# A change to a kernel

A Trainium2 kernel in raw Bass. Each change is traced through the code before it is run; then its result is given, and at the end why.

## The inputs

From the reference program:

~~~python
kernel_name = 'mk_seq_postln_d1_jaxref_r8_7db3f8'
_drawn_inputs = setup_inputs
def setup_inputs(seed: int=0):
    np.random.seed(seed)
    _w = jnp.asarray
    def _L0_attn_setup():
        import jax, jax.numpy as jnp
        import numpy as np
        N_HEADS = 16
        key = jax.random.key(seed)
        ks = jax.random.split(key, 8)
        B, T, D = (2, 256, 128)
        hd, rank = (D // N_HEADS, 32)
        std = 0.02
        inp = {'x': jax.random.normal(ks[0], (B, T, D), jnp.float32), 'Wq': jax.random.normal(ks[1], (D, D), jnp.float32) * std, 'bq': jnp.zeros((D,), jnp.float32), 'Wk': jax.random.normal(ks[2], (D, D), jnp.float32) * std, 'bk': jnp.zeros((D,), jnp.float32), 'Wv': jax.random.normal(ks[3], (D, D), jnp.float32) * std, 'bv': jnp.zeros((D,), jnp.float32), 'Wo': jax.random.normal(ks[4], (D, D), jnp.float32) * std, 'bo': jnp.zeros((D,), jnp.float32), 'U': jnp.linalg.qr(jax.random.normal(ks[5], (hd, rank), jnp.float32))[0], 'V': jnp.linalg.qr(jax.random.normal(ks[6], (hd, rank), jnp.float32))[0]}
        return inp
    _L0_attn_in = _L0_attn_setup()
    def _L0_ffn_setup():
        import jax, jax.numpy as jnp
        import numpy as np
        D_MODEL = 128
        NUM_EXPERTS = 8
        HIDDEN = 512
        TOP_K = 2
        key = jax.random.key(seed)
        ks = jax.random.split(key, 6)
        x = jax.random.normal(ks[0], (2, 128, D_MODEL), dtype=jnp.float32)
        gate_w = jax.random.normal(ks[1], (NUM_EXPERTS, D_MODEL), dtype=jnp.float32) * (1.0 / np.sqrt(D_MODEL))
        w1 = jax.random.normal(ks[2], (NUM_EXPERTS, HIDDEN, D_MODEL), dtype=jnp.float32) * (1.0 / np.sqrt(D_MODEL))
        b1 = jax.random.normal(ks[3], (NUM_EXPERTS, HIDDEN), dtype=jnp.float32) * 0.01
        w2 = jax.random.normal(ks[4], (NUM_EXPERTS, D_MODEL, HIDDEN), dtype=jnp.float32) * (1.0 / np.sqrt(HIDDEN))
        b2 = jax.random.normal(ks[5], (NUM_EXPERTS, D_MODEL), dtype=jnp.float32) * 0.01
        return {'x': x, 'gate_w': gate_w, 'w1': w1, 'b1': b1, 'w2': w2, 'b2': b2}
    _L0_ffn_in = _L0_ffn_setup()
    _d = {'L0_attn_x': _L0_attn_in['x'], 'L0_attn_Wq': _L0_attn_in['Wq'], 'L0_attn_bq': _L0_attn_in['bq'], 'L0_attn_Wk': _L0_attn_in['Wk'], 'L0_attn_bk': _L0_attn_in['bk'], 'L0_attn_Wv': _L0_attn_in['Wv'], 'L0_attn_bv': _L0_attn_in['bv'], 'L0_attn_Wo': _L0_attn_in['Wo'], 'L0_attn_bo': _L0_attn_in['bo'], 'L0_attn_U': _L0_attn_in['U'], 'L0_attn_V': _L0_attn_in['V'], 'L0_ffn_gate_w': _L0_ffn_in['gate_w'], 'L0_ffn_w1': _L0_ffn_in['w1'], 'L0_ffn_b1': _L0_ffn_in['b1'], 'L0_ffn_w2': _L0_ffn_in['w2'], 'L0_ffn_b2': _L0_ffn_in['b2']}
    _x0 = _d['L0_attn_x']
    _d['L0_attn_x'] = jax.random.normal(jax.random.fold_in(jax.random.key(seed), 1), (16, 512, 128), dtype=_x0.dtype)
    del _x0
    return _d
def setup_inputs(seed=0):
    import zlib
    import numpy as np
    out = dict(_drawn_inputs(seed))
    spreads = {'L0_attn_bq': (0.0, 0.8),
     'L0_attn_bk': (0.0, 0.8),
     'L0_attn_bv': (0.0, 0.1),
     'L0_attn_bo': (0.0, 0.1)}
    factors = {'L0_attn_Wq': 8.0,
     'L0_attn_Wk': 8.0,
     'L0_attn_Wv': 3.771,
     'L0_ffn_b1': 8.0,
     'L0_ffn_b2': 8.0}
    for name, (base, spread) in spreads.items():
        noise = np.random.default_rng([zlib.crc32(name.encode()), seed]).standard_normal(out[name].shape)
        drawn = base * np.exp(spread * noise) if base else spread * noise
        out[name] = jnp.asarray(drawn.astype(out[name].dtype))
    for name, factor in factors.items():
        out[name] = (out[name] * factor).astype(out[name].dtype)
    return out
~~~

## The kernel

This version passes the check below. Parts that the changes do not touch are left out, as marked.

~~~python
import concourse.bass as bass
from concourse import mybir
import struct
from contextlib import ExitStack
B, T, D = 16, 512, 128
H, R = 16, 8
E, HID = 8, 512
P = 128
QT = T // P
HB = HID // P
EPS = 1e-5
HG = 4
UNITS = H * QT
# ... lines 14 to 16 left out
MAX_ROW = 96
STACK = MAX_ROW + 3
P_RING = 16
AV_LAG = 7
CAP = B * T + P
TILES = 2 * B * T // P + E
ROW = D + 2
TOP_STEPS = 19
V_COLS = R + 1
Q_RUNS = ((0, 0, 3), (3, 0, 2), (5, 0, 1))
K_RUNS = ((0, 0, 3), (3, 1, 2), (5, 2, 1))
def av_schedule():
    at = {}
    for j in range(UNITS // 4):
        for half, off in enumerate((0, 2) if j % QT else (1, 3)):
            last, slot = divmod(4 * j + AV_LAG + off, UNITS)
            at.setdefault(slot, []).append((j, half, bool(last)))
# ... lines 34 to 50 left out
def is_first(b):
    return isinstance(b.i, int) and b.c == -2
def wait(engine, sem, value):
    if isinstance(value, int) and value <= 0:
        return
    engine.wait_ge(sem, value)
def build_layer(nc, x, wq, bq, wk, bk, wv, bv, wo, bo, u, v, gate_w, w1, b1, w2, b2, out):
# ... lines 58 to 64 left out
    x1_d = nc.dram_tensor("x1_d", (B * T, D), fp32, kind="Internal").ap()
    routed_d = nc.dram_tensor("routed_d", (E * CAP + P, ROW), fp32, kind="Internal").ap()
    y_d = nc.dram_tensor("y_d", (2 * B * T, D), fp32, kind="Internal").ap()
    i32 = mybir.dt.int32
    top = ExitStack()
    def sem(name):
        return top.enter_context(nc.semaphore(name))
    with top:
        def sb(name, shape, dt=fp32):
            return top.enter_context(nc.sbuf_tensor(name, shape, dt))
# ... lines 75 to 88 left out
        tile_no = sb("tile_no", [1, TILES])
        next_row_i = sb("next_row_i", [1, E], i32)
        tile_expert = sb("tile_expert", [1, TILES], i32)
        tile_row = sb("tile_row", [1, TILES], i32)
        W1, W2, B1, B2 = slice(0, HID), slice(HID, 2 * HID), slice(2 * HID, 2 * HID + HB), slice(2 * HID + HB, 2 * HID + HB + D)
        experts = sb("experts", [P, E, B2.stop])
        att = ExitStack()
        with att:
            def asb(name, shape, dt=fp32):
                return att.enter_context(nc.sbuf_tensor(name, shape, dt))
# ... lines 99 to 102 left out
            x_in = [asb(f"x_in{n}", [P, QT, D]) for n in range(2)]
            x_res = [asb(f"x_res{n}", [P, QT, D]) for n in range(2)]
            x_bo = asb("x_bo", [P, QT, D])
# ... lines 106 to 121 left out
            res = asb("res", [P, QT, D])
# ... lines 123 to 130 left out
            before = asb("before", [P, P], bf16)
# ... lines 132 to 154 left out
            b1_n = asb("b1_n", [E * HB, P])
            w1_n = probs[:, 0:P_RING // 2, :].rearrange("p n (h d) -> p (n h) d", d=D)
            w2_n = probs[:, P_RING // 2:P_RING, :]
            tile_no_i = asb("tile_no_i", [1, TILES], i32)
# ... lines 159 to 164 left out
            past, past_jump = (probs[0:1, n:n + 4, :].rearrange("p n t -> p (n t)")[:, 0:TILES * E].rearrange("p (t e) -> p t e", e=E) for n in (0, 4))
            table_f = asb("table_f", [1, 3, TILES])
# ... lines 167 to 177 left out
            st_ps = [att.enter_context(nc.psum_tensor(f"st_ps{n}", [P, T], fp32)) for n in range(2)]
            sm_ps = [att.enter_context(nc.psum_tensor(f"sm_ps{n}", [P, 2, T], fp32)) for n in range(2)]
            av_ps = att.enter_context(nc.psum_tensor("av_ps", [P, T], fp32))
            misc_ps = att.enter_context(nc.psum_tensor("misc_ps", [P, T], fp32))
# ... lines 182 to 196 left out
            with nc.Block() as block:
                @block.sync
                def _(sp):
# ... lines 200 to 205 left out
                    sp.dma_start(bo_b[:, :], bo.rearrange("(a n) -> a n", a=1).to_broadcast([P, D])).then_inc(bo_loaded, 16)
# ... lines 207 to 215 left out
                def _(pool):
# ... lines 217 to 246 left out
                    nc.gpsimd.iota(tile_no_i[:, :], pattern=[[1, TILES]], base=0, channel_multiplier=0).then_inc(place_ready, 1)
                @block.tensor
                def _(pe):
                    pe.wait_ge(const_ready, 3)
                    pe.wait_ge(vu_loaded, 32)
                    for n in range(2):
                        last = nc.tensor.matmul(misc_ps[:, n * R:(n + 1) * R], rep[:, :, :].rearrange("p h d -> p (h d)"),
                                                vu[:, n, :], start=True, stop=True)
                    last.then_inc(pe_setup, 1)
# ... lines 256 to 259 left out
                    nc.tensor.transpose(st_ps[1][:, E:E + E * HB], b1_n[:, :], ident[0:E * HB, 0:E * HB])
# ... lines 261 to 275 left out
                def _(dve):
# ... lines 277 to 280 left out
                    mask_h = head_mask[:, :].unsqueeze(1).to_broadcast([P, R, H])
                    mask_r = head_mask[:, :].unsqueeze(2).to_broadcast([P, H, R])
                    nc.vector.tensor_tensor(v_rh[:, :, :], vu_rep[:, 0, :].unsqueeze(2).to_broadcast([P, R, H]), mask_h, ALU.mult).then_inc(dve_setup, 1)
                    nc.vector.tensor_tensor(v_hr[:, :, :], vu_rep[:, 0, :].unsqueeze(1).to_broadcast([P, H, R]), mask_r, ALU.mult).then_inc(dve_setup, 1)
                    nc.vector.tensor_tensor(u_hr[:, :, :], vu_rep[:, 1, :].unsqueeze(1).to_broadcast([P, H, R]), mask_r, ALU.mult).then_inc(dve_setup, 1)
                    dve.wait_ge(b_loaded, 48)
                    nc.vector.tensor_copy(bv_wide[:, :], bcols[:, 2:3].to_broadcast([P, P])).then_inc(dve_setup, 1)
# ... lines 288 to 290 left out
                    nc.vector.tensor_copy(experts[:, :, B1], st_ps[1][:, E:E + E * HB].rearrange("p (e h) -> p e h", h=HB)).then_inc(dve_setup, 1)
# ... lines 292 to 307 left out
            names = ("xt_done q_done k_done v_done maxt_done yt_done ynt_done wo_done st_done sm_done av_done "
                     "xt_sb q_sb k_sb ynt_sb y_ready exp_done "
# ... lines 310 to 347 left out
            with nc.Block() as block:
                @block.tensor
                def _(pe):
                    def body(b, cur, nxt, proj, prev, prev2):
                        n1, n2, p1, p2 = b + 1, b + 2, b + -1, b + -2
                        def misc(s):
# ... lines 354 to 358 left out
                            if s == 7 and proj:
# ... lines 360 to 362 left out
                                for t in range(QT):
                                    last = nc.tensor.transpose(misc_ps[:, t * P:(t + 1) * P], x_in[n2.parity][:, t, :], ident[:, :])
                                last.then_inc(S["xt_done"], 1)
                            if s == 10 and proj:
                                pe.wait_ge(S["xt_sb"], n2.count(1, 1))
# ... lines 368 to 376 left out
                            if s == 19 and prev:
                                pe.wait_ge(S["yn_sb"], p1.count(HG, 4))
                                for t in range(QT):
                                    last = nc.tensor.transpose(misc_ps[:, t * P:(t + 1) * P], y_norm[:, t, :, :].rearrange("p h r -> p (h r)"), ident[:, :])
                                last.then_inc(S["ynt_done"], 1)
                            if s == 22 and prev:
                                pe.wait_ge(S["ynt_sb"], p1.count(1, 1))
                                for t in range(QT):
                                    last = nc.tensor.matmul(misc_ps[:, t * P:(t + 1) * P], y_t[:, t * P:(t + 1) * P], wo_t[:, :], start=True, stop=True)
                                last.then_inc(S["wo_done"], 1)
                            if s == 25 and prev2:
# ... lines 388 to 390 left out
                                for t in range(QT + 1):
                                    for k in range(t):
                                        last = nc.tensor.matmul(misc_ps[:, t * E:(t + 1) * E], ones[:, :], chosen_any[p2.parity][:, k, :],
# ... lines 394 to 397 left out
                                last.then_inc(S["rank_done"], 1)
# ... lines 399 to 403 left out
                            if s == 33 and nxt:
                                wait(pe, S["yn_sb"], b.count(HG, 1) if cur else 0)
                                wait(pe, S["k_sb"], n2.count(1, 1) if proj else 0)
                                wait(pe, S["xt_sb"], n1.count(1, 1))
                                for t in range(QT):
                                    last = nc.tensor.matmul(misc_ps[:, t * P:(t + 1) * P], x_t[n1.parity][:, t * P:(t + 1) * P], wv_t[:, :], start=True, stop=True)
                                last.then_inc(S["v_done"], 1)
# ... lines 411 to 418 left out
                            if s == 47 and prev:
# ... lines 420 to 422 left out
                                for t in range(QT):
                                    last = nc.tensor.transpose(misc_ps[:, t * P:(t + 1) * P], rows[p1.parity][0][:, t, 0:D], ident[:, :])
                                last.then_inc(S["x1t_done"], 1)
                            if s == 51 and prev:
                                pe.wait_ge(S["x1t_sb"], p1.count(1, 1))
                                for t in range(QT):
                                    last = nc.tensor.matmul(misc_ps[:, t * E:(t + 1) * E], x1_t[:, t * P:(t + 1) * P], gate_t[:, :], start=True, stop=True)
                                last.then_inc(S["logits_done"], 1)
# ... lines 431 to 434 left out
                        def y_transpose(n, hg):
                            pe.wait_ge(S["y_ready"], n.count(HG, hg + 1))
                            for t in range(QT):
                                last = nc.tensor.transpose(misc_ps[:, t * P:(t + 1) * P], y_sb[hg % 2][:, t * P:(t + 1) * P], ident[:, :])
                            last.then_inc(S["yt_done"], 1)
                        def av(n, j, half):
# ... lines 441 to 448 left out
                            for g in range(HG):
                                last = nc.tensor.matmul(av_ps[32 * g:32 * g + V_COLS, queries], v_one[n.parity][:, kb, HG * hg + g, :],
                                                        probs[:, (4 * j + g) % P_RING, queries], start=(kb == 0 and half == 0), stop=(kb == QT - 1 and half == 1),
                                                        tile_position=(0, 32 * g))
                            if half == 1:
                                last.then_inc(S["av_done"], 1)
                        idle_scores = nxt and not cur
                        if not idle_scores and isinstance(b.i, int) and b.c == 0:
                            pe.wait_ge(experts_copied, 2 * E)
                        def transpose_expert(e):
# ... lines 459 to 461 left out
                            for h in range(HB):
                                nc.tensor.transpose(st_ps[0][:, h * P:(h + 1) * P], w1_n[:, e * HB + h, :], ident[:, :])
                                last = nc.tensor.transpose(st_ps[1][:, h * P:(h + 1) * P], w2_n[:, e, h * P:(h + 1) * P], ident[:, :])
                            last.then_inc(experts_ps, 1)
                        for s in range(UNITS):
# ... lines 467 to 477 left out
                            if nxt:
# ... lines 479 to 483 left out
                                last = nc.tensor.matmul(sm_ps[(s // 2) % 2][:, s % 2, :], q_stack[n1.parity][0:MAX_ROW, h, g * P:(g + 1) * P],
                                                        k_stack[n1.parity][0:MAX_ROW, h, :], start=True, stop=True)
                                if s % 2 == 1:
                                    last.then_inc(S["sm_done"], 1)
# ... lines 488 to 492 left out
                def _(act):
                    def body(b, cur, nxt, proj, prev, prev2):
# ... lines 495 to 499 left out
                        def copy_expert(e):
                            act.wait_ge(experts_ps, e + 1)
                            nc.scalar.activation(experts[:, e, W1], st_ps[0][:, :], ACT.Copy).then_inc(experts_copied, 1)
                            nc.scalar.activation(experts[:, e, W2], st_ps[1][:, :], ACT.Copy).then_inc(experts_copied, 1)
                        for s in range(UNITS):
# ... lines 505 to 508 left out
                            if s == 8 and proj:
                                act.wait_ge(S["xt_done"], n2.count(1, 1))
                                wait(act, S["v_done"], b.count(1, 1))
                                nc.scalar.activation(x_t[n2.parity][:, :], misc_ps[:, :], ACT.Copy).then_inc(S["xt_sb"], 1)
# ... lines 513 to 524 left out
                            if s == 60 and prev:
                                act.wait_ge(S["x1_ready"], p1.count(QT, QT))
                                nc.scalar.activation(rows[p1.parity][1][:, :, 0:D], rows[p1.parity][0][:, :, 0:D], ACT.Copy).then_inc(S["copied"], 1)
# ... lines 528 to 543 left out
                def _(dve):
                    def body(b, cur, nxt, proj, prev, prev2):
# ... lines 546 to 550 left out
                        def y_normalise(n, hg):
# ... lines 552 to 556 left out
                            nc.vector.tensor_tensor(y_norm[:, :, HG * hg:HG * hg + HG, :], ps[:, :, :, 0:R],
                                                    inv_sum[:, hg, :, :].unsqueeze(3).to_broadcast([P, QT, HG, R]), ALU.mult).then_inc(S["yn_sb"], 1)
# ... lines 559 to 569 left out
                        def scale_out(n):
# ... lines 571 to 573 left out
                            for t in range(QT):
                                nc.vector.tensor_scalar(rows[n.parity][0][:, t, 0:D], res[:, t, :], mean_var[:, t, 0:1], rstd[:, t:t + 1],
                                                        ALU.subtract, ALU.mult).then_inc(S["x1_ready"], 1)
                        def choose(n, k):
                            lg = misc_ps[:, 0:QT * E].rearrange("p (t e) -> p t e", e=E)
                            wide = lambda t: t[:, :].unsqueeze(2).to_broadcast([P, QT, E])
# ... lines 580 to 614 left out
                            elif k in (18, 19):
                                step = nc.vector.tensor_tensor(rw[k - 18][:, :, D], best[k - 18][:, :], pair_inv[:, :], ALU.mult)
# ... lines 617 to 621 left out
                        def route(n, k):
# ... lines 623 to 630 left out
                            if k == 0:
                                step = nc.vector.tensor_tensor(slot[:, :, :], before_tile, next_row[:, :].unsqueeze(1).to_broadcast([P, QT, E]), ALU.add)
# ... lines 633 to 640 left out
                            elif k == 7:
                                for w in range(2):
                                    step = nc.vector.tensor_copy(rw[w][:, :, D + 1].bitcast(i32), place_f[:, w, :])
# ... lines 644 to 650 left out
                        for s in range(UNITS):
# ... lines 652 to 670 left out
                            if s == 34 and nxt:
                                dve.wait_ge(S["v_done"], n1.count(1, 1))
                                wait(dve, S["av_done"], b.count(16, 0))
                                nc.vector.tensor_tensor(v_one[n1.parity][:, :, :, 0:R], misc_ps[:, :].rearrange("p (t h r) -> p t h r", t=QT, h=H),
                                                        bv_b[:, :].rearrange("p (h r) -> p h r", h=H).unsqueeze(1).to_broadcast([P, QT, H, R]),
# ... lines 676 to 708 left out
                    step(8, nc.vector.tensor_tensor(past[:, :, :], last_tile[:, :].unsqueeze(1).to_broadcast([1, TILES, E]),
                                                    tile_no[:, :].unsqueeze(2).to_broadcast([1, TILES, E]), ALU.is_le))
                    step(9, nc.vector.tensor_reduce(table_f[:, 0, :], past[:, :, :], AX.X, ALU.add))
                    step(10, nc.vector.tensor_scalar(tile_expert[:, :], table_f[:, 0, :], float(E - 1), None, ALU.min))
                    step(11, nc.vector.tensor_tensor(past_jump[:, :, :], past[:, :, :], jump[:, :].unsqueeze(1).to_broadcast([1, TILES, E]), ALU.mult))
# ... lines 714 to 717 left out
                def _(pool):
                    def body(b, cur, nxt, proj, prev, prev2):
# ... lines 720 to 728 left out
                        if prev:
                            pool.wait_ge(xres_loaded[p1.parity], p1.count_parity(16, 16))
                            wait(pool, S["res_ready"], p1.count(1, 0))
                            nc.gpsimd.tensor_tensor(x_bo[:, :, :], x_res[p1.parity][:, :, :], bo_b[:, :].unsqueeze(1).to_broadcast([P, QT, D]),
# ... lines 733 to 749 left out
                        if prev2:
                            for w in range(2):
                                for t in range(QT):
                                    nc.gpsimd.indirect_dma_start(
                                        routed_d, bass.IndirectOffsetOnAxis(ap=slot_i[p2.parity][:, w, t:t + 1], axis=0),
                                        rows[p2.parity][w][:, t, :], None).then_inc(scattered[p2.parity], 16)
                    for k, (clear, n) in enumerate(((clear_q, 0), (ones_k, 0), (clear_q, 1), (ones_k, 1))):
                        clear(nc.gpsimd, n).then_inc(cleared_pool, 1)
                        pool.wait_ge(cleared_pool, k + 1)
                    schedule(pool, body)
                @block.sync
                def _(sp):
                    def body(b, cur, nxt, proj, prev, prev2):
                        n1, n2, p1, p2 = b + 1, b + 2, b + -1, b + -2
                        row_of = {n: sp.snap(n.row()) if not isinstance(n.i, int) else n.row() for n in (n2, b, p1)}
                        def tokens(dram, n):
                            return dram[bass.ds(row_of[n], T), :].rearrange("(t p) d -> p t d", p=P)
                        def max_rows(n, half):
                            sp.wait_ge(S["maxsplit_done"], n.count(2, half + 1))
                            for part in range(3):
                                sp.dma_start(q_stack[n.parity][MAX_ROW + part:MAX_ROW + part + 1, half * H // 2:(half + 1) * H // 2, :].rearrange("a h (t p) -> a (h t) p", p=P),
                                             max_parts[half][:, part, :]).then_inc(maxrow_loaded[half], 16)
                        def stacks(n, hg):
                            heads = slice(HG * hg, HG * hg + HG)
                            for slot, part, count in K_RUNS:
                                source = k_parts_d[n.parity][part * R:(part + 1) * R, heads, :].rearrange("(c r) h t -> c r h t", c=1)
                                sp.dma_start(k_stack[n.parity][slot * R:(slot + count) * R, heads, :],
                                             source.to_broadcast([count, R, HG, T])).then_inc(stack_loaded[hg], 16)
                            for slot, part, count in Q_RUNS:
                                sp.dma_start(q_stack[n.parity][slot * R:(slot + count) * R, heads, :],
                                             q_parts_d[n.parity][part * R:(part + count) * R, heads, :]).then_inc(stack_loaded[hg], 16)
                        if is_first(b):
                            sp.wait_ge(cleared, 1)
                            sp.wait_ge(cleared_pool, 2)
                        if is_first(p1):
                            sp.wait_ge(cleared, 2)
                            sp.wait_ge(cleared_pool, 4)
                        if proj and not is_first(b) and not is_first(p1):
                            wait(sp, S["xt_done"], b.count(1, 1))
                            sp.dma_start(x_in[n2.parity][:, :, :], tokens(x_rows, n2)).then_inc(x_loaded[n2.parity], 16)
                        if nxt:
                            wait(sp, S["sm_done"], b.count(32, 32))
                            stacks(n1, HG - 1)
                        if cur:
                            wait(sp, S["xbo_ready"], p1.count(1, 0))
                            sp.dma_start(x_res[b.parity][:, :, :], tokens(x_rows, b)).then_inc(xres_loaded[b.parity], 16)
                            max_rows(b, 1)
                        if proj:
                            for parts_d, parts, done in ((q_parts_d, q_parts, 1), (k_parts_d, k_parts, 2)):
                                sp.wait_ge(S["split_done"], n2.count(2, done))
                                sp.dma_start(parts_d[n2.parity].rearrange("(s r) h t -> s (r h) t", r=R).rearrange("s p t -> p s t"),
                                             parts[:, :, :]).then_inc(S["parts_stored"], 16)
                        if prev:
                            sp.wait_ge(S["x1_ready"], p1.count(QT, QT))
                            sp.dma_start(tokens(x1_d, p1), rows[p1.parity][0][:, :, 0:D]).then_inc(x1_stored[p1.parity], 16)
                        if nxt:
                            max_rows(n1, 0)
                        if proj:
                            sp.wait_ge(S["parts_stored"], n2.count(32, 32))
                            stacks(n2, 0)
                            stacks(n2, 1)
                            wait(sp, S["sm_done"], n1.count(32, 24))
                            stacks(n2, 2)
                        if is_first(b):
                            sp.dma_start(w1_n, w1.rearrange("e (h p) d -> p (e h) d", p=P)).then_inc(experts_loaded, 16)
                            sp.dma_start(w2_n, w2.rearrange("e d h -> d e h")).then_inc(experts_loaded, 16)
                            sp.dma_start(experts[:, :, B2], b2.rearrange("(a e) d -> a e d", a=1).to_broadcast([P, E, D])).then_inc(b2_loaded, 16)
                    schedule(sp, body)
                    sp.wait_ge(b2_loaded, 16)
                    sp.wait_ge(table_step, 1)
                    for e in range(E):
                        end = sp.value_load(next_row_i[0:1, e:e + 1], min_val=e * CAP, max_val=e * CAP + B * T)
                        sp.dma_start(routed_d[bass.ds(end, P), :], pad_rows[:, :]).then_inc(pads_stored, 16)
                    sp.wait_ge(pads_stored, 16 + 16 * E)
                    for n in range(2):
                        sp.wait_ge(x1_stored[n], 16 * (B // 2))
                        sp.wait_ge(scattered[n], B // 2 * 8 * 16)
        moe, fin = ExitStack(), ExitStack()
        x1_sb = fin.enter_context(nc.sbuf_tensor("x1_sb", [P, B, QT, D], fp32))
        x1_back = sem("x1_back")
        with moe:
# ... lines 831 to 839 stand in the diff
            y_out = [msb(f"y_out{n}", [P, D]) for n in range(RING)]
            up_ps = [moe.enter_context(nc.psum_tensor(f"up_ps{n}", [P, HID], fp32)) for n in range(4)]
            down_ps = [moe.enter_context(nc.psum_tensor(f"down_ps{n}", [P, D], fp32)) for n in range(2)]
            xt_ps = [moe.enter_context(nc.psum_tensor(f"xt_ps{n}", [P, P], fp32)) for n in range(2)]
            names = "xt_done xt_out w_copied up_done biased relu_out down_done y_bias_done y_done"
            M = {n: sem("moe_" + n) for n in names.split()}
            rows_loaded = [sem(f"rows_loaded{n}") for n in range(RING)]
            y_scattered = [sem(f"y_scattered{n}") for n in range(RING)]
            def loop_tiles(engine, step):
                for u in range(RING):
                    step(0, u)
                with engine.Fori(1, TILES // RING - 1) as i:
                    for u in range(RING):
                        step(i, u)
                for u in range(RING):
                    step(TILES // RING - 1, u)
            def before_last(i, u):
                return (i, u - 2) if u >= 2 else (i - 1, u + RING - 2)
            with nc.Block() as block:
                @block.sync
                def _(sp):
                    def load(i, u):
                        row = sp.value_load(tile_row[0:1, bass.ds(i * RING + u, 1)], min_val=0, max_val=E * CAP)
                        wait(sp, y_scattered[u], i * 16)
                        sp.dma_start(x_rows_sb[u][:, :], routed_d[bass.ds(row, P), :]).then_inc(rows_loaded[u], 16)
                        if isinstance(i, int) and i:
                            per_tile = B // RING
                            for b in range(u * per_tile, (u + 1) * per_tile):
                                sp.dma_start(x1_sb[:, b, :, :], x1_d[b * T:(b + 1) * T, :].rearrange("(t p) d -> p t d", p=P)).then_inc(x1_back, 16)
                    loop_tiles(sp, load)
                    for n in range(RING):
                        sp.wait_ge(y_scattered[n], 16 * (TILES // RING))
                @block.tensor
# ... lines 873 to 894 stand in the diff
                        pi, pu = before_last(i, u)
                        ni, nu = (i, u + 1) if u < RING - 1 else (i + 1, 0)
                        has_last = not (isinstance(i, int) and i == 0 and u < 2)
                        has_next = not (isinstance(i, int) and i == TILES // RING - 1 and u == RING - 1)
                        if has_next:
                            x_transpose(ni, nu)
                        up(i, u)
                        if has_last:
                            down(pi, pu)
                    x_transpose(0, 0)
                    loop_tiles(pe, step)
                    for u in (RING - 2, RING - 1):
                        down(TILES // RING - 1, u)
                @block.scalar
# ... lines 909 to 935 stand in the diff
                        ni, nu = (i, u + 1) if u < RING - 1 else (i + 1, 0)
                        has_last = not (isinstance(i, int) and i == 0 and u < 2)
                        has_next = not (isinstance(i, int) and i == TILES // RING - 1 and u == RING - 1)
# ... lines 939 to 947 stand in the diff
                    x_out(0, 0)
                    loop_tiles(dve, step)
                    for u in (RING - 2, RING - 1):
                        y(TILES // RING - 1, u)
                @block.gpsimd
                def _(pool):
                    def weight(i, u):
                        pool.wait_ge(M["y_bias_done"], i * RING + (u + 1))
                        wait(pool, y_scattered[u], i * 16)
                        wait(pool, M["y_done"], i * RING + u)
                        nc.gpsimd.tensor_tensor(y_out[u][:, :], y_bias[u % 2][:, :], x_rows_sb[u][:, D:D + 1].to_broadcast([P, D]),
                                                ALU.mult).then_inc(M["y_done"], 1)
                    def scatter(u):
                        nc.gpsimd.indirect_dma_start(y_d, bass.IndirectOffsetOnAxis(ap=x_rows_sb[u][:, D + 1:D + 2].bitcast(i32), axis=0),
                                                     y_out[u][:, :], None, bounds_check=2 * B * T - 1, oob_is_err=False).then_inc(y_scattered[u], 16)
                    def step(i, u):
                        weight(i, u)
                        if not (isinstance(i, int) and i == 0 and u == 0):
                            scatter((u - 1) % RING)
                    loop_tiles(pool, step)
                    pool.wait_ge(M["y_done"], TILES)
                    scatter(RING - 1)
        with fin:
            def fsb(name, shape, dt=fp32):
                return fin.enter_context(nc.sbuf_tensor(name, shape, dt))
            y_in = [[fsb(f"y_in{n}_{w}", [P, QT, D]) for w in range(2)] for n in range(4)]
            f_sum = [fsb(f"f_sum{n}", [P, QT, D]) for n in range(2)]
            f_res = [fsb(f"f_res{n}", [P, QT, D]) for n in range(4)]
            f_stats = fsb("f_stats", [P, QT, 6])
            f_mv = [fsb(f"f_mv{n}", [P, QT, 2]) for n in range(2)]
            f_ve = [fsb(f"f_ve{n}", [P, QT]) for n in range(2)]
            f_rstd = [fsb(f"f_rstd{n}", [P, QT]) for n in range(2)]
            f_shift = [fsb(f"f_shift{n}", [P, QT]) for n in range(2)]
            f_out = [fsb(f"f_out{n}", [P, QT, D]) for n in range(4)]
            F = {n: sem("fin_" + n) for n in "sum res stats mv ve rstd shift out".split()}
            f_loaded = [sem(f"f_loaded{n}") for n in range(4)]
            f_stored = [sem(f"f_stored{n}") for n in range(4)]
            def loop_batches(engine, step):
                for u in range(4):
                    step(0, u)
                with engine.Fori(1, B // 4 - 1) as i:
                    for u in range(4):
                        step(i, u)
                for u in range(4):
                    step(B // 4 - 1, u)
            def last_batch(i, u):
                if u:
                    return i, u - 1
                return None if isinstance(i, int) and i == 0 else (i - 1, 3)
            def batch_rows(dram, first, engine):
                if not isinstance(first, int):
                    first = engine.snap(first)
                return dram[bass.ds(first, T), :].rearrange("(t p) d -> p t d", p=P)
            with nc.Block() as block:
                @block.sync
                def _(sp):
                    def load(i, u):
                        sources = [batch_rows(y_d, (i * 4 + u) * T + w * B * T, sp) for w in range(2)]
                        wait(sp, F["sum"], i * 4 + (u - 3))
                        for w in range(2):
                            sp.dma_start(y_in[u][w][:, :, :], sources[w]).then_inc(f_loaded[u], 16)
                    loop_batches(sp, load)
                @block.gpsimd
                def _(pool):
                    def rstd_of(i, u):
                        pool.wait_ge(F["mv"], (i * 4 + (u + 1)) * QT)
                        nc.gpsimd.tensor_tensor(f_ve[u % 2][:, :], f_mv[u % 2][:, :, 1], eps_t[:, :], ALU.add).then_inc(F["ve"], 1)
                        pool.wait_ge(F["ve"], i * 4 + (u + 1))
                        wait(pool, F["out"], (i * 4 + (u - 1)) * QT)
                        nc.gpsimd.tensor_tensor(f_rstd[u % 2][:, :], f_ve[u % 2][:, :], neg_half[:, :], ALU.pow).then_inc(F["rstd"], 1)
                    def step(i, u):
                        pool.wait_ge(f_loaded[u], i * 32 + 32)
                        wait(pool, F["res"], i * 4 + (u - 1))
                        nc.gpsimd.tensor_tensor(f_sum[u % 2][:, :, :], y_in[u][0][:, :, :], y_in[u][1][:, :, :], ALU.add).then_inc(F["sum"], 1)
                        if last_batch(i, u):
                            rstd_of(*last_batch(i, u))
                    loop_batches(pool, step)
                    rstd_of(B // 4 - 1, 3)
                @block.vector
                def _(dve):
# ... lines 1028 to 1033 left out
                    def step(i, u):
                        dve.wait_ge(F["sum"], i * 4 + (u + 1))
                        wait(dve, F["out"], (i * 4 + (u - 3)) * QT)
                        rows = x1_sb[:, bass.ds(i * 4 + u, 1), :, :].rearrange("p b t d -> p (b t) d")
# ... lines 1038 to 1072 left out
def kernel(**inputs):
# ... lines 1074 to 1082 left out
    args.append(nc.dram_tensor("out", (B, T, D), mybir.dt.float32, kind="ExternalOutput").ap())
    build_layer(nc, *args)
    return run_bass_kernel_spmd(nc, [arrays], core_ids=[0]).results[0]["out"]
~~~

## The check

Each version is built for the chip and then run in the instruction-level simulator with its race detector on. The run must end, and the outputs must be finite and agree with the reference within bounds. A version can fail by a data race, a semaphore race, a deadlock, NaN or inf, wrong values, a read of memory that it has not written, or a refusal by the build. The simulator fills memory that was never written with NaN and refuses most reads of bytes that still belong to an earlier tile. The race detector takes semaphore waits and drains, with what follows from them, as order. Queue order serves between TensorE's matmuls and transposes, except in the row-tile case below; on another engine it does not order a compute instruction's write after an earlier compute instruction's read, whatever the distance. It also counts as data races, when nothing orders them, two engines on one PSUM bank and 32-partition quadrant, reads included; two matmuls from different row tiles of one tiling mode into one bank and quadrant; and two Pool instructions in which different Q7 cores both read or both write the same 16 partitions, the cores being counted from each operand's start partition. A wait on an engine's compute instruction covers its earlier compute instructions. Most reads of SBUF or PSUM bytes last written under another tensor's name are refused, padding included.

## Change 1, to the kernel above

~~~diff
--- before.py
+++ after.py
@@ -831,9 +831,10 @@
             def msb(name, shape, dt=fp32):
                 return moe.enter_context(nc.sbuf_tensor(name, shape, dt))
             RING = 8
+            W_AHEAD = 3
             x_rows_sb = [msb(f"x_rows_sb{n}", [P, ROW]) for n in range(RING)]
             xt_sb = [msb(f"xt_sb{n}", [P, P]) for n in range(2)]
-            w_cur = [msb(f"w_cur{n}", [P, B2.stop]) for n in range(4)]
+            w_cur = [msb(f"w_cur{n}", [P, B2.stop]) for n in range(RING)]
             hidden = [msb(f"hidden{n}", [P, HB, P]) for n in range(4)]
             hidden_r = [msb(f"hidden_r{n}", [P, HB, P]) for n in range(4)]
             y_bias = [msb(f"y_bias{n}", [P, D]) for n in range(2)]
@@ -873,22 +874,20 @@
                 def _(pe):
                     def x_transpose(i, u):
                         pe.wait_ge(rows_loaded[u], i * 16 + 16)
-                        wait(pe, M["xt_out"], i * RING + (u - 1))
                         nc.tensor.transpose(xt_ps[u % 2][:, :], x_rows_sb[u][:, 0:D], ident[:, :]).then_inc(M["xt_done"], 1)
                     def up(i, u):
                         pe.wait_ge(M["xt_out"], i * RING + (u + 1))
-                        pe.wait_ge(M["w_copied"], i * RING + (u + 1))
-                        wait(pe, M["biased"], i * RING + (u - 3))
+                        if isinstance(i, int) and i == 0 and u < W_AHEAD:
+                            pe.wait_ge(M["w_copied"], u + 1)
                         for h in range(HB):
-                            last = nc.tensor.matmul(up_ps[u % 4][:, h * P:(h + 1) * P], w_cur[u % 4][:, h * P:(h + 1) * P], xt_sb[u % 2][:, :],
+                            last = nc.tensor.matmul(up_ps[u % 4][:, h * P:(h + 1) * P], w_cur[u][:, h * P:(h + 1) * P], xt_sb[u % 2][:, :],
                                                     start=True, stop=True)
                         last.then_inc(M["up_done"], 1)
                     def down(i, u):
                         pe.wait_ge(M["relu_out"], i * RING + (u + 1))
-                        wait(pe, M["y_bias_done"], i * RING + (u - 1))
                         for h in range(HB):
                             last = nc.tensor.matmul(down_ps[u % 2][:, :], hidden_r[u % 4][:, h, :],
-                                                    w_cur[u % 4][:, HID + h * D:HID + (h + 1) * D],
+                                                    w_cur[u][:, HID + h * D:HID + (h + 1) * D],
                                                     start=(h == 0), stop=(h == HB - 1))
                         last.then_inc(M["down_done"], 1)
                     def step(i, u):
@@ -909,27 +908,26 @@
                 def _(act):
                     def copy_w(i, u):
                         e = act.value_load(tile_expert[0:1, bass.ds(i * RING + u, 1)], min_val=0, max_val=E - 1)
-                        wait(act, M["y_bias_done"], i * RING + (u - 3))
-                        nc.scalar.activation(w_cur[u % 4][:, :], experts[:, bass.ds(e, 1), :].rearrange("p a h -> p (a h)"),
+                        wait(act, M["y_bias_done"], i * RING + (u - 7))
+                        nc.scalar.activation(w_cur[u][:, :], experts[:, bass.ds(e, 1), :].rearrange("p a h -> p (a h)"),
                                              ACT.Copy).then_inc(M["w_copied"], 1)
                     def step(i, u):
-                        if not (isinstance(i, int) and i == TILES // RING - 1 and u == RING - 1):
-                            copy_w(*((i, u + 1) if u < RING - 1 else (i + 1, 0)))
+                        if not (isinstance(i, int) and i == TILES // RING - 1 and u + W_AHEAD >= RING):
+                            copy_w(*((i, u + W_AHEAD) if u + W_AHEAD < RING else (i + 1, u + W_AHEAD - RING)))
                         act.wait_ge(M["biased"], i * RING + (u + 1))
-                        wait(act, M["down_done"], i * RING + (u - 3))
                         nc.scalar.activation(hidden_r[u % 4][:, :, :], hidden[u % 4][:, :, :], ACT.Relu).then_inc(M["relu_out"], 1)
-                    copy_w(0, 0)
+                    for u in range(W_AHEAD):
+                        copy_w(0, u)
                     loop_tiles(act, step)
                 @block.vector
                 def _(dve):
                     def x_out(i, u):
                         dve.wait_ge(M["xt_done"], i * RING + (u + 1))
-                        wait(dve, M["up_done"], i * RING + (u - 1))
                         nc.vector.tensor_copy(xt_sb[u % 2][:, :], xt_ps[u % 2][:, :]).then_inc(M["xt_out"], 1)
                     def y(i, u):
                         dve.wait_ge(M["down_done"], i * RING + (u + 1))
                         wait(dve, M["y_done"], i * RING + (u - 1))
-                        nc.vector.tensor_tensor(y_bias[u % 2][:, :], down_ps[u % 2][:, :], w_cur[u % 4][:, B2],
+                        nc.vector.tensor_tensor(y_bias[u % 2][:, :], down_ps[u % 2][:, :], w_cur[u][:, B2],
                                                 ALU.add).then_inc(M["y_bias_done"], 1)
                     def step(i, u):
                         pi, pu = before_last(i, u)
@@ -939,9 +937,8 @@
                         if has_next:
                             x_out(ni, nu)
                         dve.wait_ge(M["up_done"], i * RING + (u + 1))
-                        wait(dve, M["relu_out"], i * RING + (u - 3))
                         nc.vector.tensor_tensor(hidden[u % 4][:, :, :], up_ps[u % 4][:, :].rearrange("p (h t) -> p h t", t=P),
-                                                w_cur[u % 4][:, B1].unsqueeze(2).to_broadcast([P, HB, P]),
+                                                w_cur[u][:, B1].unsqueeze(2).to_broadcast([P, HB, P]),
                                                 ALU.add).then_inc(M["biased"], 1)
                         if has_last:
                             y(pi, pu)
~~~

### Trace

Step 1. Hunks in order. With k = 8i+u, TILES = 2·16·512/128 + 8 = 136, so k runs 0..135 and i runs 0..16.
- Hunk 1: `W_AHEAD = 3`; `w_cur` grows from 4 slots to 8.
- Hunk 2, PE: drops `xt_out` from `x_transpose`, `biased` from `up` and `y_bias_done` from `down`; `w_copied` stays only for k < 3; `w_cur[u]` indexing.
- Hunk 3, ACT: `copy_w` waits `y_bias_done` at `u - 7` and runs three tiles ahead; relu loses `down_done`.
- Hunk 3, DVE: `x_out` loses `up_done`; `y` reads `w_cur[u]`.
- Hunk 4, DVE: the bias add loses `relu_out` and reads `w_cur[u]`.

Step 2. Space. A slot is 1024+4+128 = 1156 fp32, 4624 bytes. Eight give 36992, and `experts` another 36992. `x1_sb` is 32768, `x_rows_sb` 4160, `hidden` with `hidden_r` 16384, and `xt_sb`, `y_bias` and `y_out` together 6144. That is about 133 KB against roughly 208 KiB usable, with only the other `top` tensors to add. Growth is 18.5 KB; room remains on what is printed.

Step 3. Orders per engine.
- PE: T(0); step k: T(k+1), up(k), down(k-2). After step 135: down(134), down(135).
- ACT: copy 0, 1, 2; step k: copy(k+3), relu(k).
- DVE: X(0); step k: X(k+1), bias(k), y(k-2). After step 135: y(134), y(135).
- Pool: weight(k), scatter(k-1).

A wait on a compute instruction's semaphore covers that engine's earlier compute instructions, by the check's rule.

Step 4. Can T(k) overwrite `xt_ps[k%2]` while X(k-2) still reads it? T(k) issues in PE step k-1, after up(k-2), which waited `M["xt_out"]` ≥ k-1, the count of X(k-2). For k=2, T(2) follows up(0), which waited 1. For k=135, T(135) follows up(133), which waited 134. Ordered throughout.

Step 5. Does up(k) see its weights once the wait is gone? k=0, 1, 2 wait explicitly for 1, 2, 3. For k=3, PE has passed down(0), which waited `relu_out` ≥ 1; ACT issued copy(3) before relu(0) in step 0, so it is covered. In general down(k-3) in PE step k-1 waited `relu_out` ≥ k-2, and copy(k) precedes relu(k-3). For k=135, down(132) waited 133 and copy(135) was in ACT step 132. The same wait reaches DVE readers through `up_done` and `down_done`.

Step 6. up(k) overwrites `up_ps[k%4]`, last read by bias(k-4). The same down(k-3) wait implies relu(k-3), which waited `biased` ≥ k-2. bias(k-4) has count k-3. Covered, and k=135 is not a special case because down(132) still sits in PE step 134.

Step 7. Does down(k) still follow y(k-2), the last reader of `down_ps[k%2]`? The deleted line was `wait(pe, M["y_bias_done"], i * RING + (u - 1))`. A middle case is k=20: down(20) sits in PE step 22 after up(22), which waited `xt_out` ≥ 23, that is X(22). X(22) is issued in DVE step 21, after y(18) in DVE step 20. So y(18) is covered. First use, k=2: down(2) follows up(4), which waits for X(4) in DVE step 3; y(0) is in DVE step 2. Also covered. The cover comes from up(k+2), which must exist.

Step 8. The tail has no such up. Last in-loop case: down(133) follows up(135), waiting for X(135) in DVE step 134; y(131) is in DVE step 133, good. Now down(134), issued after the loop, i=16, u=6, writes `down_ps[0]`. Its reader to beat is y(132), u=4, `down_ps[0]`, in DVE step 134. That step runs X(135), bias(134), y(132). PE's latest `xt_out` wait is 136, meaning X(135), which precedes y(132). The remaining wait is `relu_out` ≥ 135: relu(134) waited `biased` ≥ 135, meaning bias(134), again before y(132). The deleted wait would have been `y_bias_done` ≥ 133, exactly y(132).

Step 9. Is there any other path from y(132) to down(134)? ACT's last copy is copy(135), waiting `y_bias_done` ≥ 128, so it reaches y(127) only. PE's `rows_loaded` wait for tile 135 goes through `load`, which waits `y_scattered[7]` ≥ 256: sixteen scatters, the last that of tile 127. That reaches y(127). Pool's `y_done` is not waited on by PE, and y(132) itself waits only for `down_done` ≥ 133 and `y_done` ≥ 131. Nothing joins them. PE's write and DVE's read hit the same bytes and the same bank in all quadrants. The PSUM page of the Trainium skill says such an overlap is not arbitrated and raises a collision error.

Step 10. down(135) has the same shape: it writes `down_ps[1]`, read by y(133) in DVE step 135 after bias(135). Its wait `relu_out` ≥ 136 ends at bias(135). y(133) is uncovered too.

Step 11. Remaining removals.
- relu(k) writes `hidden_r[k%4]`, read by down(k-4): `biased` ≥ k+1 implies up(k), which follows down(k-3) on PE. For k=135 down(132) precedes up(135). Fine.
- X(k) writes `xt_sb[k%2]`, read by up(k-2): bias(k-2) in DVE step k-2 waited `up_done` ≥ k-1, and X(k) is in step k-1. Fine.
- bias(k) writes `hidden[k%4]`, read by relu(k-4): `up_done` ≥ k+1 implies down(k-3), which waited `relu_out` ≥ k-2. Fine.

Step 12. copy(k) overwrites `w_cur[k%8]`, last used by tile k-8. `y_bias_done` ≥ k-7 is y(k-8), which followed down(k-8) by `down_done`, and up and the bias add come earlier still. Indices: i=15, u=5 gives copy(128); i=16 stops after u=4 with copy(135), so 136 copies. For a stall, copy(k) in ACT step k-3 needs y(k-8) from DVE step k-6, which needs relu only up to k-8, already issued. No cycle.

Step 13. Weighing. Steady state is held by the `xt_out` wait of up(k+2), but both trailing `down` calls lack it. The unordered pairs are y(132) with down(134) and y(133) with down(135). The missing order holds on every schedule; the actual timing may well put y(132) before relu(134) ends, so values could come out right, yet a detector that counts waits and drains, not timing, should report it. The forecast is a data race on `down_ps` at the last two tiles, with no earlier fault found.

Verdict before the run: it fails with a data race (chance of passing: 5 in 100).

### Result

The version failed with a data race.

~~~text
PsumBankConflict: PSUM bank conflict (core 0): PE WRITE(down_ps0) and the earlier DVE READ(down_ps0) both use PSUM bank 4, partitions 0-31, and nothing orders them: the earlier instruction is DVE instruction #1832 and engine PE is only synchronized with DVE instructions through #1831.
Prior Instruction I-10783 : DVE TensorTensor wait:S[moe_y_done]>=131 out=[dt.float32@y_bias0_set:[[128, 128], [1, 128]]] in=[dt.float32@down_ps0_set:[[128, 128], [1, 128]], dt.float32@w_cur4_set+1028:[[1156, 128], [1, 128]]] op=AluOpType.add  update:S[moe_y_bias_done]++1
Current Instruction I-10044 :  PE Matmult wait:S[moe_relu_out]>=135 out=[dt.float32@down_ps0_set:[[128, 128], [1, 128]]] in=[dt.float32@w_cur6_set+512:[[1156, 128], [1, 128]], dt.float32@hidden_r2_set:[[512, 128], [1, 128]]] start_tensor_calc=True stop_tensor_calc=False tile_size=(128, 128) tile_position=(0, 0) 
~~~

## Trying a fix

Step 8 found it: DVE's `moe_y_done` >= 131 with `w_cur4` is y(132), and PE's `moe_relu_out` >= 135 with `w_cur6` is down(134) on `down_ps0`. Step 10's down(135) needs the same cure: `y_bias_done` at 133 and 134, only in the tail.

~~~diff
--- before.py
+++ after.py
@@ -904,4 +904,5 @@
                     loop_tiles(pe, step)
                     for u in (RING - 2, RING - 1):
+                        pe.wait_ge(M["y_bias_done"], TILES - RING + (u - 1))
                         down(TILES // RING - 1, u)
                 @block.scalar
~~~

For u = 6 and 7 the waits are 133 and 134, the counts of y(132) and y(133), so both PSUM reuses are ordered. y(132) needs only down(132), and y(133) only down(133), both already issued, so no cycle forms. In-loop tiles keep the `xt_out` cover of step 7, and space is unchanged. A second fault hidden behind the first remains possible, but steps 4 to 12 recount without one. Chance of passing: 93 in 100.

The patched version passed the check.

The run confirms that order before the last two `down` calls was all the check still lacked; it was not run on a chip. The waits cure the fault with exact counts, giving up the deleted wait's removal for those two tiles. The forecast's "y(132) needs only down(132), and y(133) only down(133)" is false: both also wait on `y_done`, and y(133) follows bias(135), which needs up(135). No cycle results.

## Why change 1 failed

The deciding rule, that two engines on one bank and quadrant need an order, stands in the check and in the PSUM page of the Trainium skill. Before the change, the `y_bias_done` wait inside `down` gave that order directly, in the loop and after it. An actual overlap on a chip can also corrupt the read, so the missing order is a real hazard there; whether the two would overlap was not run.

The trace in hindsight. The forecast was right, for the real cause. Steps 8 and 9 decided it, with the pair, both wait values and the one-instruction gap as the message shows. Step 9 has one false count: the scatter of tile 127 "reaches y(127)". That scatter is issued in Pool step 128 after weight(128), whose wait is `y_bias_done` ≥ 129, so it reaches y(128); this is still short of y(132). Step 10's second pair, y(133) with down(135), is not in the message; the patched version orders it by waiting for 134, and no run tried it without that wait, so its need rests on the printed code. Step 2 rested partly on left-out `top` tensors; the program reached the race check, which settles the space doubt. The pass with only the tail waits added supports steps 4 to 7, 11 and 12.

To carry over. When a wait is dropped from a software-pipelined loop because a later stage's wait covers it, check the drained calls after the loop, where that later stage no longer runs, and find which instruction the last remaining wait reaches.
